# A change to a kernel

A Trainium2 kernel in raw Bass. Each change is traced through the code before it is run; then its result is given, and at the end why.

## The inputs

From the reference program:

~~~python
kernel_name = 'mk_conv_preact_d2_conv_nchw64_r2_a839ab'
~~~

The reference program's inputs, by name, type and shape:

~~~text
x: float32 [32, 32, 56, 56]
L0_conv_weight: float32 [32, 3136, 288]
L0_conv_bias: float32 [32, 3136]
L1_conv_W_emb: float32 [32, 32]
L1_conv_b_emb: float32 [32]
L1_conv_W_att: float32 [64, 1]
L1_conv_b_att: float32 [1]
L1_conv_W_conv: float32 [64, 32]
L1_conv_b_conv: float32 [32]
L1_conv_gamma: float32 [32]
L1_conv_beta: float32 [32]
~~~

## The kernel

This version passes the check below. Parts that the changes do not touch are left out, as marked.

~~~python
from contextlib import ExitStack
import concourse.bass as bass
from concourse import mybir
FP32 = mybir.dt.float32
U32 = mybir.dt.uint32
ALU = mybir.AluOpType
ACT = mybir.ActivationFunctionType
AX = mybir.AxisListType
BATCH, C, H, W = 32, 32, 56, 56
N = H * W
K = 3
IN_DIM = C * K * K
NEIGHBOURS = 16
P = 128
PER = P // C
# ... lines 16 to 18 left out
CH = 448
NCH = N // CH
QN = N // PER
QH = H // PER
ROWLEN = C + 2
TCOLS = 112
TSTEP = N // TCOLS
def gate(engine, sem, value, passed):
    engine.wait_ge(sem, value)
    engine.sem_inc(passed, 1)
def normalise_input(nc, x, xg):
    x_rows = x.rearrange("b c h w -> (b c) (h w)")
    with ExitStack() as stack:
        enter = stack.enter_context
        x_in = enter(nc.sbuf_tensor("x_in", [P, 2, N], FP32))
# ... lines 34 to 43 left out
        cleared = enter(nc.semaphore("n0_cleared"))
        chain = enter(nc.semaphore("n0_chain"))
# ... lines 46 to 57 left out
        def _(pool):
            with pool.Fori(0, GROUPS // 2) as i:
                for par in range(2):
                    g = i * 2 + par
                    pool.wait_ge(normed, g + 1)
                    pool.dma_start(x_in[:, par, :], x_rows[bass.ds(g * P, P), :]).then_inc(x_loaded[par], 16)
        @block.vector
        def _(dve):
            nc.vector.memset(padded[:], 0.0).then_inc(cleared, 1)
            nc.vector.memset(eps[:], EPS).then_inc(cleared, 1)
            nc.vector.memset(zero_row[:], 0.0).then_inc(cleared, 1)
            with dve.Fori(0, GROUPS // 2) as i:
                for par in range(2):
# ... lines 71 to 79 left out
                    nc.vector.scalar_tensor_tensor(shift[:, par:par + 1], moments[:, par, 0:1], -1.0, scale[:, par:par + 1],
                                                   ALU.mult, ALU.mult).then_inc(coef_ready, 1)
                    dve.sem_clear(chain)
        @block.scalar
        def _(act):
            act.sem_inc(normed, x_free_credit)
            act.wait_ge(cleared, 3)
# ... lines 87 to 96 left out
        def _(sp):
            for par in range(2):
                sp.sem_inc(stored[par], 16 * PER)
            sp.wait_ge(cleared, 3)
            sp.dma_start(xg[:, 0, :, :].rearrange("c b w -> c (b w)"), zero_row[:, :]).then_inc(border_stored, 16)
            sp.dma_start(xg[:, HP - 1, :, :].rearrange("c b w -> c (b w)"), zero_row[:, :]).then_inc(border_stored, 16)
            with sp.Fori(0, GROUPS // 2) as i:
                for par in range(2):
                    g = i * 2 + par
                    sp.wait_ge(normed, g + 1 + x_free_credit)
                    for j in range(PER):
                        sp.dma_start(xg[:, 1:1 + H, bass.ds(g * PER + j, 1), :].rearrange("c h b w -> c h (b w)"),
# ... lines 109 to 112 left out
def convolve(nc, weight, xg, conv):
    SLOTS = 4
    CHUNKS = W // (2 * SLOTS)
    KC = K * C
    with ExitStack() as stack:
        enter = stack.enter_context
        windows = enter(nc.sbuf_tensor("windows", [KC, 2, PER, BATCH * WP], FP32))
        w_in = enter(nc.sbuf_tensor("w_in", [P, 2, SLOTS, IN_DIM], FP32))
        w_turned = enter(nc.sbuf_tensor("w_turned", [KC, 4, K * P], FP32))
        conv_sb = enter(nc.sbuf_tensor("conv_sb", [P, BATCH, QN], FP32))
        ident = enter(nc.sbuf_tensor("ident_c", [P, P], FP32))
        w_ps = enter(nc.psum_tensor("w_ps", [P, 2, 512], FP32))
        conv_ps = enter(nc.psum_tensor("conv_ps", [P, 2, SLOTS, P], FP32))
# ... lines 126 to 135 left out
        passed = enter(nc.semaphore("c_passed"))
# ... lines 137 to 141 left out
        def each_half(engine, body):
            with engine.Fori(0, QH // 2) as t:
                for r in range(2):
                    row = t * 2 + r
                    body(row, None, None, r, None)
                    with engine.Fori(0, CHUNKS) as j:
                        for u in range(2):
                            body(row, (row * CHUNKS + j) * (2 * SLOTS) + u * SLOTS, j, r, u)
        @block.sync
        def _(sp):
            def body(row, before, j, r, u):
                if u is None:
                    sp.wait_ge(multiplied, row * W + W)
                    for k in range(K):
                        sp.dma_start(windows[k:KC:K, r, :, :],
                                     xg_rows[:, bass.ds(row + k, PER, QH), :]).then_inc(win_loaded[r], 16)
                    return
                sp.wait_ge(turned, before + SLOTS)
                for q in range(PER):
                    at = (row * W + j * (2 * SLOTS) + (u * SLOTS + q * QN)) * IN_DIM
                    sp.dma_start(w_in[C * q:C * (q + 1), u, :, :].rearrange("o s i -> o (s i)"),
                                 weight_rows[:, bass.ds(at, SLOTS * IN_DIM)]).then_inc(w_loaded[u], 16)
# ... lines 164 to 170 left out
        def _(pool):
            nc.gpsimd.memset(ident[:], 0.0).then_inc(ident_ready, 1)
            pool.wait_ge(ident_ready, 1)
            nc.gpsimd.affine_select(out=ident[:], in_=ident[:], compare_op=ALU.not_equal, fill=1.0, base=0,
                                    pattern=[[-1, P]], channel_multiplier=1).then_inc(ident_ready, 1)
        @block.tensor
        def _(pe):
# ... lines 178 to 180 left out
            def turn(before, s, u):
                pe.wait_ge(wt_ready, before + (s + 1))
                for k in range(K):
                    last = nc.tensor.transpose(w_ps[0:KC, s % 2, k * P:(k + 1) * P], w_in[:, u, s, k::K], ident[:])
                last.then_inc(turned, 1)
            def body(row, before, j, r, u):
                if u is None:
                    gate(pe, win_loaded[r], (row - r) * (8 * K) + 16 * K, passed)
                    return
                pe.wait_ge(w_loaded[u], (row * CHUNKS + j) * (16 * PER) + 16 * PER)
                turn(before, 0, u)
                pe.wait_ge(copied, (row * CHUNKS + j) * 2 + (u + 1))
                for s in range(SLOTS):
                    if s + 1 < SLOTS:
                        turn(before, s + 1, u)
                    pe.wait_ge(wt_ready, before + (s + 1 + WT_FREE))
                    for k in range(K):
                        x_k = windows[:, r, :, :].rearrange("p q (b w) -> p q b w", w=WP)[:, :, :, bass.ds(j * (2 * SLOTS) + (u * SLOTS + s + k), 1)]
                        last = nc.tensor.matmul(conv_ps[:, u, s, :], w_turned[:, s, k * P:(k + 1) * P], x_k,
                                                start=k == 0, stop=k == K - 1)
                    last.then_inc(multiplied, 1)
            each_half(pe, body)
        @block.scalar
        def _(act):
            act.sem_inc(wt_ready, WT_FREE)
            def body(row, before, j, r, u):
                if u is None:
                    return
                for s in range(SLOTS):
                    act.wait_ge(turned, before + (s + 1 + TURN_FREE))
                    act.wait_ge(multiplied, before + (s - SLOTS + 1 + MUL_FREE))
                    nc.scalar.activation(w_turned[:, s, :], w_ps[0:KC, s % 2, 0:K * P], ACT.Copy).then_inc(wt_ready, 1)
            each_half(act, body)
        @block.vector
        def _(dve):
            dve.sem_inc(copied, COPY_FREE)
            def body(row, before, j, r, u):
                if u is None:
                    return
                dve.wait_ge(multiplied, before + (SLOTS + MUL_FREE))
                for q in range(PER):
                    rows = slice(C * q, C * (q + 1))
                    last = nc.vector.tensor_copy(
                        conv_sb[rows, :, bass.ds(row * W + (j * (2 * SLOTS) + u * SLOTS), SLOTS)],
                        conv_ps[rows, u, :, C * q:C * q + BATCH].rearrange("p s b -> p b s"))
                last.then_inc(copied, 1)
            each_half(dve, body)
def prepare(nc, x, conv, bias, W_emb, W_att, feat, unit, base, half_sq, table):
    conv_rows, base_rows = conv.rearrange("b c n -> (b c) n"), base.rearrange("b c n -> (b c) n")
    x_rows = x.rearrange("b c h w -> (b c) (h w)")
    TBANK = 3
    TBANKS = -(-TSTEP // TBANK)
    TRING = 4
    TW = PER * ROWLEN
    STORES = 2 + 3 * PER
    with ExitStack() as stack:
        enter = stack.enter_context
        x1_sb = enter(nc.sbuf_tensor("x1_sb", [P, 2, N], FP32))
        x_sb = enter(nc.sbuf_tensor("x_sb", [P, 2, N], FP32))
        feat_sb = enter(nc.sbuf_tensor("feat_sb", [P, 2, N], FP32))
        unit_sb = enter(nc.sbuf_tensor("unit_sb", [P, 2, N], FP32))
        squares = enter(nc.sbuf_tensor("squares", [P, N], FP32))
        bias_sb = enter(nc.sbuf_tensor("bias_sb", [P, N], FP32))
        table_sb = enter(nc.sbuf_tensor("table_sb", [TCOLS, 2, PER, TSTEP, ROWLEN], FP32))
        half_sb = enter(nc.sbuf_tensor("half_sb", [PER, N], FP32))
# ... lines 246 to 249 left out
        to_table = enter(nc.sbuf_tensor("to_table", [P, PER, ROWLEN], FP32))
# ... lines 251 to 253 left out
        table_ps = enter(nc.psum_tensor("table_ps", [P, TRING, 512], FP32))
        const_loaded = enter(nc.semaphore("p_const"))
        cleared = enter(nc.semaphore("p_cleared"))
        shares_made = enter(nc.semaphore("p_shares"))
        const_ready = enter(nc.semaphore("p_ready"))
        chain = enter(nc.semaphore("p_chain"))
        chain_act = enter(nc.semaphore("p_chain_act"))
# ... lines 261 to 283 left out
        def _(sp):
            for par in range(2):
                sp.sem_inc(stored[par], 16 * STORES)
            for b in range(PER):
                sp.dma_start(bias_sb[C * b:C * (b + 1), :], bias[:, :]).then_inc(const_loaded, 16)
                with nc.allow_non_contiguous_dma(reason="a small weight"):
# ... lines 290 to 292 left out
            with sp.Fori(0, GROUPS // 2) as i:
                for par in range(2):
                    g = i * 2 + par
                    sp.wait_ge(feat_ready, g + 1)
                    for b in range(PER):
                        sp.dma_start(feat[:, bass.ds((g * PER + b) * N, N)], feat_sb[C * b:C * (b + 1), par, :]).then_inc(stored[par], 16)
                    sp.wait_ge(base_ready, g + 1)
                    sp.dma_start(base_rows[bass.ds(g * P, P), :], x_sb[:, par, :]).then_inc(stored[par], 16)
                    sp.wait_ge(unit_ready, g + 1)
                    for b in range(PER):
                        sp.dma_start(unit[:, bass.ds((g * PER + b) * N, N)], unit_sb[C * b:C * (b + 1), par, :]).then_inc(stored[par], 16)
                    sp.wait_ge(table_ready, g * TBANKS + (TBANKS + 1))
                    for b in range(PER):
                        sp.dma_start(table[bass.ds((g * PER + b) * N, N), :].rearrange("(p k) c -> p (k c)", k=TSTEP),
                                       table_sb[:, par, b, :, :].rearrange("p k c -> p (k c)")).then_inc(stored[par], 16)
                    sp.wait_ge(half_ready, g * 2 + 3)
                    sp.dma_start(half_sq[bass.ds(g * PER * N, PER * N)].rearrange("(b n) -> b n", n=N), half_sb[:, :]).then_inc(stored[par], 16)
# ... lines 310 to 312 left out
        def _(dve):
            nc.vector.memset(eps[:], EPS).then_inc(chain, 1)
            nc.vector.memset(halves[:], 0.0).then_inc(chain, 1)
            nc.vector.memset(to_table[:], 0.0).then_inc(cleared, 1)
# ... lines 317 to 320 left out
            dve.wait_ge(cleared, 2)
# ... lines 322 to 328 left out
            with dve.Fori(0, GROUPS // 2) as i:
                for par in range(2):
# ... lines 331 to 333 left out
                    nc.vector.tensor_tensor(x1_g, x1_g, x_sb[:, par, :], ALU.add).then_inc(chain, 1)
                    dve.wait_ge(chain, 1)
                    nc.vector.tensor_tensor(x1_g, x1_g, bias_sb[:, :], ALU.add).then_inc(chain, 1)
# ... lines 337 to 344 left out
                    nc.vector.scalar_tensor_tensor(col(par, shift), col(par, mean), -1.0, col(par, scale),
                                                   ALU.mult, ALU.mult).then_inc(coef_ready, 1)
# ... lines 347 to 359 left out
        def _(act):
            act.wait_ge(const_ready, 1)
            with act.Fori(0, GROUPS // 2) as i:
                for par in range(2):
# ... lines 364 to 371 left out
                    nc.scalar.activation(squares[:, :], feat_sb[:, par, :], ACT.Square,
                                         accum_out=col(par, sumsq)).then_inc(chain_act, 1)
# ... lines 374 to 376 left out
                    nc.scalar.activation(unit_sb[:, par, :], feat_sb[:, par, :], ACT.Copy,
# ... lines 378 to 384 left out
                    for c0, n in ((0, 4), (4, 3)):
                        act.wait_ge(half_made, g * NCH + (c0 + n + 1))
                        nc.scalar.activation(half_sb[:, c0 * CH:(c0 + n) * CH].rearrange("p (a b) -> p a b", b=CH),
                                             half_ps[0:PER, 0:n, 0:CH], ACT.Copy).then_inc(half_ready, 1)
                    act.sem_clear(chain_act)
        @block.tensor
        def _(pe):
# ... lines 392 to 395 left out
            with pe.Fori(0, GROUPS // 2) as i:
                for par in range(2):
                    g = i * 2 + par
                    pe.wait_ge(feat_ready, g + 1)
                    for t in range(TBANKS):
# ... lines 401 to 404 left out
                        for k in range(t * TBANK, min((t + 1) * TBANK, TSTEP)):
                            at = (k - t * TBANK) * TW
                            last = nc.tensor.matmul(table_ps[0:TCOLS, t % TRING, at:at + TW],
                                                    feat_sb[:, par, k::TSTEP], to_table[:].rearrange("p b c -> p (b c)"),
                                                    start=True, stop=True)
                        last.then_inc(table_made, 1)
                    pe.wait_ge(squares_ready, g + 1)
                    for c in range(NCH):
                        pe.wait_ge(half_ready, g * 2 + (1 if c < 4 else 2))
                        nc.tensor.matmul(half_ps[0:PER, c % 4, 0:CH], halves[:], squares[:, c * CH:(c + 1) * CH],
                                         start=True, stop=True).then_inc(half_made, 1)
        @block.gpsimd
        def _(pool):
            pool.sem_inc(half_ready, 1)
            pool.sem_inc(table_ready, 1)
            pool.wait_ge(cleared, 1)
            nc.gpsimd.affine_select(out=to_table[:, :, 0:C], in_=to_table[:, :, 0:C], compare_op=ALU.not_equal, fill=1.0,
                                    base=0, pattern=[[-C, PER], [-1, C]], channel_multiplier=1).then_inc(cleared, 1)
            with pool.Fori(0, GROUPS // 2) as i:
                for par in range(2):
                    g = i * 2 + par
                    pool.wait_ge(stored[par], (i + 1) * (16 * STORES))
                    pool.dma_start(x1_sb[:, par, :], conv_rows[bass.ds(g * P, P), :]).then_inc(loaded[par], 16)
                    pool.dma_start(x_sb[:, par, :], x_rows[bass.ds(g * P, P), :]).then_inc(loaded[par], 16)
                    pool.wait_ge(feat_ready, g + 1)
                    nc.gpsimd.tensor_tensor(x_sb[:, par, :], x1_sb[:, par, :], feat_sb[:, par, :], ALU.add).then_inc(base_ready, 1)
TILES = PER * N // P
HALF_TILES = TILES // 2
TAIL = N % P
FULL = N // P
TURN_LAG = 3
ATT_LAG = 2
PEEL = 4
def each_tile(engine, body, between=None):
    for half in range(2):
        first = half * HALF_TILES
        b = 2 * half
        for k in range(first, first + PEEL):
            body(k, k % 2, k // 2, b)
        if between is not None:
            between(half)
        for k0, count, batch in ((first + PEEL, FULL - PEEL, b), (first + FULL, 1, None), (first + FULL + 1, FULL, b + 1)):
            if batch is None:
                body(k0, k0 % 2, k0 // 2, (b, b + 1))
                continue
            with engine.Fori(0, count // 2) as i:
                for u in range(2):
                    k = k0 + u
                    body(i * 2 + k, k % 2, i + k // 2, batch)
def attend(nc, feat, unit, half_sq, table, W_emb, b_emb, W_att, b_att, W_conv, b_conv, y):
    BANK = 512
    BANKS = [(c, min(BANK, N - c)) for c in range(0, N, BANK)]
    NB = len(BANKS)
    LAST = NB * BANK
    KD = C + 2
    F0 = 64
# ... lines 461 to 466 stand in the diff
        queries = enter(nc.sbuf_tensor("queries", [KD, 2, P], FP32))
# ... lines 468 to 479 stand in the diff
        total = enter(nc.sbuf_tensor("total", [P, 2], FP32))
        inverse = enter(nc.sbuf_tensor("inverse", [P, 1], FP32))
        attn = enter(nc.sbuf_tensor("attn", [P, NEIGHBOURS], FP32))
        weighted = enter(nc.sbuf_tensor("weighted", [P, NEIGHBOURS, C], FP32))
        summed = enter(nc.sbuf_tensor("summed", [P, 2, C], FP32))
        y_sb = enter(nc.sbuf_tensor("y_sb", [C, 2, N], FP32))
        ident = enter(nc.sbuf_tensor("ident_a", [P, P], FP32))
        emb_bias = enter(nc.sbuf_tensor("emb_bias", [C + 1, 1], FP32))
        spread = enter(nc.sbuf_tensor("spread", [C + 1, P], FP32))
        att_own = enter(nc.sbuf_tensor("att_own", [C + 1, 1], FP32))
        att_other = enter(nc.sbuf_tensor("att_other", [C + 1, 1], FP32))
        att_bias = enter(nc.sbuf_tensor("att_bias", [P, 1], FP32))
        to_y = enter(nc.sbuf_tensor("to_y", [F0 + C, C], FP32))
        ps = enter(nc.psum_tensor("psum", [P, 8 * BANK], FP32))
        cleared = enter(nc.semaphore("a_cleared"))
        const_loaded = enter(nc.semaphore("a_const"))
        spread_ready = enter(nc.semaphore("a_spread"))
        bias_made = enter(nc.semaphore("a_bias"))
        const_ready = enter(nc.semaphore("a_ready"))
        ident_ready = enter(nc.semaphore("a_ident"))
        half0_loaded = enter(nc.semaphore("a_half0"))
        half1_loaded = enter(nc.semaphore("a_half1"))
        scored = enter(nc.semaphore("a_scored"))
        scores_in = enter(nc.semaphore("a_scores_in"))
# ... lines 504 to 509 stand in the diff
        pe_passed = enter(nc.semaphore("a_pe_passed"))
        dve_passed = enter(nc.semaphore("a_dve_passed"))
        near0a = enter(nc.semaphore("a_near0a"))
        near0b = enter(nc.semaphore("a_near0b"))
        near1a = enter(nc.semaphore("a_near1a"))
        near1b = enter(nc.semaphore("a_near1b"))
        logits_ready = enter(nc.semaphore("a_logits"))
        exp_ready = enter(nc.semaphore("a_exp"))
        summed_ready = enter(nc.semaphore("a_summed"))
        sums_turned = enter(nc.semaphore("a_turned"))
        sums_in = enter(nc.semaphore("a_sums_in"))
        y_made = enter(nc.semaphore("a_y_made"))
        y_in = enter(nc.semaphore("a_y_in"))
        y_stored0 = enter(nc.semaphore("a_y_stored0"))
        y_stored1 = enter(nc.semaphore("a_y_stored1"))
        chain = enter(nc.semaphore("a_chain"))
# ... lines 526 to 537 stand in the diff
                sp.dma_start(att_own[C:C + 1, :], b_att.rearrange("(k o) -> k o", o=1)).then_inc(const_loaded, 16)
                sp.dma_start(att_other[0:C, :], W_att[C:2 * C, :]).then_inc(const_loaded, 16)
                sp.dma_start(to_y[0:C, :], W_conv[0:C, :]).then_inc(const_loaded, 16)
                sp.dma_start(to_y[C:C + 1, :], b_conv.rearrange("(o k) -> o k", o=1)).then_inc(const_loaded, 16)
                sp.dma_start(to_y[F0:F0 + C, :], W_conv[C:2 * C, :]).then_inc(const_loaded, 16)
            def load_half(g, half):
                sp.wait_ge(y_made, g * YG + (half + 1) * (YG // 2))
                cols = slice(half * 2 * N, (half + 1) * 2 * N)
                at = bass.ds(g * COLS + half * 2 * N, 2 * N)
# ... lines 547 to 555 stand in the diff
                    sp.wait_ge(scored, tile * NB + (STAGE_FREE - NB))
                    sp.dma_start(queries[0:C, par, :], unit[:, bass.ds(tile * P, P)]).then_inc(staged[par], 16)
                    sp.dma_start(queries[C + 1:C + 2, par, :], half_sq_row[:, bass.ds(tile * P, P)]).then_inc(staged[par], 16)
                def between(half):
                    if half == 0:
                        load_half(g, 1)
                    elif not last:
                        load_half(g + 1, 0)
                each_tile(sp, body, between)
            load_half(0, 0)
            with sp.Fori(0, GROUPS - 1) as g:
                group(g, False)
# ... lines 568 to 583 stand in the diff
        def _(pe):
            pe.sem_inc(y_made, YG)
            pe.sem_inc(scored, STAGE_FREE)
            pe.wait_ge(const_loaded, 16 * 7)
            pe.wait_ge(spread_ready, 1)
            nc.tensor.matmul(ps[:, 0:1], spread[:], att_own[:], start=True, stop=False)
            nc.tensor.matmul(ps[:, 0:1], spread[:], att_other[:], start=False, stop=True).then_inc(bias_made, 1)
# ... lines 591 to 596 stand in the diff
                    pe.wait_ge(sums_in, tile + SUMS_FREE)
                    nc.tensor.transpose(ps[0:C, LAST:LAST + P], summed[:, par, :], ident[:]).then_inc(sums_turned, 1)
                def convolve_1x1(half):
                    turned = TILES if half else HALF_TILES + PEEL - TURN_LAG
                    pe.wait_ge(sums_in, g * TILES + (turned + SUMS_FREE))
                    for c in range(2 * NCH):
                        at = half * 2 * N + c * CH
                        pe.wait_ge(y_in, g * YG + (half * (YG // 2) + c + Y_FREE))
                        nc.tensor.matmul(ps[0:C, LAST:LAST + CH], to_y[:], hidden[:, at:at + CH],
                                         start=True, stop=True).then_inc(y_made, 1)
                    gate(pe, y_in, g * YG + ((half + 1) * (YG // 2) + Y_FREE), pe_passed)
                def body(k, par, pair, batch):
                    tile = g * TILES + k
                    if isinstance(k, int) and k in (0, HALF_TILES):
                        pe.wait_ge(half_loaded[k // HALF_TILES], g * (16 * LOADS) + 16 * LOADS)
                    pe.wait_ge(staged[par], (g * (TILES // 2) + pair) * 32 + 32)
                    parts = [(0, P, batch)] if isinstance(batch, int) else [(0, TAIL, batch[0]), (TAIL, P - TAIL, batch[1])]
                    for c, (at, width) in enumerate(BANKS):
                        gate(pe, scores_in, tile * NB + (c + 1), pe_passed)
                        for r0, rows, b in parts:
# ... lines 617 to 625 stand in the diff
        @block.scalar
        def _(act):
            act.sem_inc(scores_in, BANKS_FREE)
            act.sem_inc(sums_in, SUMS_FREE)
            act.sem_inc(y_in, Y_FREE)
            for par in range(2):
                act.sem_inc(y_stored[par], 16)
# ... lines 633 to 643 stand in the diff
                def store_y(half):
                    for b in range(2):
                        act.wait_ge(y_stored[b], g * 32 + (half + 1) * 16)
                        for c in range(NCH):
                            made = half * (YG // 2) + b * NCH + c + 1
                            act.wait_ge(y_made, g * YG + (made + YG))
                            nc.scalar.activation(y_sb[:, b, c * CH:(c + 1) * CH], ps[0:C, LAST:LAST + CH], ACT.Copy).then_inc(y_in, 1)
                        act.wait_ge(y_in, g * YG + (made + Y_FREE))
                        act.dma_start(y[bass.ds(g * PER + (2 * half + b), 1), :, :].rearrange("o c n -> (o c) n"),
                                      y_sb[:, b, :]).then_inc(y_stored[b], 16)
                def body(k, par, pair, batch):
                    tile = g * TILES + k
                    act.wait_ge(scores_free, tile + (SCORES_FREE - 1))
                    for c, (at, width) in enumerate(BANKS):
# ... lines 658 to 667 stand in the diff
        @block.vector
        def _(dve):
            dve.sem_inc(scores_free, SCORES_FREE)
            dve.sem_inc(near_free, NEAR_FREE)
            dve.sem_inc(sums_turned, SUMMED_FREE)
            for t, value in ((ident, 0.0), (emb_bias, 1.0), (att_own, 0.0), (att_other, 0.0), (to_y, 0.0)):
                nc.vector.memset(t[:], value).then_inc(cleared, 1)
            nc.vector.memset(spread[:], 1.0).then_inc(chain, 1)
            nc.vector.memset(queries[C:C + 2, :, :], -1.0).then_inc(cleared, 1)
# ... lines 677 to 682 stand in the diff
            columns = [(0, 0), (0, 1), (1, 1), (2, 2), (2, 3), (3, 3)]
# ... lines 684 to 690 stand in the diff
                steps = [0]
                def step(instruction):
                    instruction.then_inc(chain, 1)
                    steps[0] += 1
# ... lines 695 to 704 stand in the diff
                    dve.wait_ge(chain, n)
                    n = step(nc.vector.reduce_max(top[:], raw, AX.X))
                    dve.wait_ge(chain, n)
                    nc.vector.tensor_scalar(shifted, raw, top[:, 0:1], None, ALU.subtract).then_inc(logits_ready, 1)
                def sums(k, par):
                    tile = g * TILES + k
                    dve.wait_ge(exp_ready, tile + 1)
                    n = step(nc.vector.reciprocal(inverse[:], total[:, par:par + 1]))
                    dve.wait_ge(chain, n)
                    n = step(nc.vector.tensor_scalar(attn[:], expd[:, par, :], inverse[:, 0:1], None, ALU.mult))
                    dve.wait_ge(chain, n)
                    n = step(nc.vector.tensor_tensor(weighted[:], near[:, par, :, 0:C],
                                                     attn[:].rearrange("p (k o) -> p k o", o=1).to_broadcast([P, NEIGHBOURS, C]), ALU.mult))
                    dve.wait_ge(chain, n)
                    dve.sem_inc(near_free, 1)
                    dve.wait_ge(sums_turned, tile + (SUMMED_FREE - 1))
                    nc.vector.tensor_reduce(summed[:, par, :], weighted[:].rearrange("p k c -> p c k"), AX.X, ALU.add).then_inc(summed_ready, 1)
                def clear_chain():
                    dve.wait_ge(chain, steps[0])
                    dve.sem_clear(chain)
                    steps[0] = 0
                def body(k, par, pair, batch):
                    tile = g * TILES + k
                    lagged = not isinstance(k, int) or k >= ATT_LAG
# ... lines 729 to 762 stand in the diff
    base_rows = base.rearrange("b c n -> (b c) n")
    out_rows = out.rearrange("b c h w -> (b c) (h w)")
    with ExitStack() as stack:
        enter = stack.enter_context
        y_all = enter(nc.sbuf_tensor("y_all", [P, GROUPS, N], FP32))
        base_sb = enter(nc.sbuf_tensor("base_sb", [P, 4, N], FP32))
        stats = enter(nc.sbuf_tensor("stats_o", [P, GROUPS * NCH, 6], FP32))
        moments = enter(nc.sbuf_tensor("moments_o", [P, 2], FP32))
        small = enter(nc.sbuf_tensor("small_o", [P, 8], FP32))
        affine = enter(nc.sbuf_tensor("affine", [P, 2], FP32))
        average = enter(nc.sbuf_tensor("average", [P, P], FP32))
        average_ps = enter(nc.psum_tensor("average_ps", [P, 2], FP32))
        cleared = enter(nc.semaphore("o_cleared"))
        const_loaded = enter(nc.semaphore("o_const"))
        average_ready = enter(nc.semaphore("o_average"))
        chain = enter(nc.semaphore("o_chain"))
        averaged = enter(nc.semaphore("o_averaged"))
        std_ready = enter(nc.semaphore("o_std"))
        coef_ready = enter(nc.semaphore("o_coef"))
        relu_ready = enter(nc.semaphore("o_relu"))
        added = enter(nc.semaphore("o_added"))
        y_loaded = [enter(nc.semaphore(f"o_y{g}")) for g in range(GROUPS)]
        base_loaded = [enter(nc.semaphore(f"o_b{g}")) for g in range(GROUPS)]
        stored = [enter(nc.semaphore(f"o_s{g}")) for g in range(GROUPS)]
        block = enter(nc.Block())
        mean, second, dev, std, scale, shift, eps, var = range(8)
        def col(i):
            return small[:, i:i + 1]
        @block.sync
        def _(sp):
            for b in range(PER):
                for i, src in enumerate((gamma, beta)):
                    sp.dma_start(affine[C * b:C * (b + 1), i:i + 1], src.rearrange("(c o) -> c o", o=1)).then_inc(const_loaded, 16)
            for g in range(GROUPS):
                sp.dma_start(y_all[:, g, :], y_rows[g * P:(g + 1) * P, :]).then_inc(y_loaded[g], 16)
            for g in range(GROUPS):
                if g >= 4:
                    sp.wait_ge(stored[g - 4], 16)
                sp.dma_start(base_sb[:, g % 4, :], base_rows[g * P:(g + 1) * P, :]).then_inc(base_loaded[g], 16)
        @block.gpsimd
        def _(pool):
            nc.gpsimd.memset(average[:], 0.0).then_inc(average_ready, 1)
            for n, d in enumerate(range(1 - PER, PER)):
                pool.wait_ge(average_ready, n + 1)
                nc.gpsimd.affine_select(out=average[:], in_=average[:], compare_op=ALU.not_equal, fill=1.0 / PER,
                                        base=C * d, pattern=[[-1, P]], channel_multiplier=1).then_inc(average_ready, 1)
            for g in range(GROUPS):
                pool.wait_ge(added, g + 1)
                pool.dma_start(out_rows[g * P:(g + 1) * P, :], y_all[:, g, :]).then_inc(stored[g], 16)
            for g in range(GROUPS):
                pool.wait_ge(stored[g], 16)
        @block.vector
        def _(dve):
            steps = [0]
            def link(instruction):
                steps[0] += 1
                instruction.then_inc(chain, 1)
                dve.wait_ge(chain, steps[0])
            link(nc.vector.memset(col(eps), EPS))
            for g in range(GROUPS):
                dve.wait_ge(y_loaded[g], 16)
                for c in range(NCH):
                    nc.vector.bn_stats(stats[:, g * NCH + c, :], y_all[:, g, c * CH:(c + 1) * CH]).then_inc(chain, 1)
                    steps[0] += 1
            dve.wait_ge(chain, steps[0])
            link(nc.vector.bn_aggr(moments[:], stats[:].rearrange("p a b -> p (a b)")))
            dve.sem_inc(cleared, 1)
# ... lines 830 to 832 left out
            link(nc.vector.tensor_tensor(col(second), col(dev), col(dev), ALU.mult))
            link(nc.vector.tensor_tensor(col(second), col(second), moments[:, 1:2], ALU.add))
            dve.sem_inc(cleared, 1)
            dve.wait_ge(averaged, 2)
            link(nc.vector.tensor_copy(col(var), average_ps[:, 1:2]))
            dve.sem_inc(cleared, 1)
# ... lines 839 to 841 left out
            link(nc.vector.tensor_tensor(col(scale), col(scale), affine[:, 0:1], ALU.mult))
            link(nc.vector.tensor_tensor(col(shift), col(scale), col(mean), ALU.mult))
            link(nc.vector.tensor_tensor(col(shift), affine[:, 1:2], col(shift), ALU.subtract))
            dve.sem_inc(coef_ready, 1)
            for g in range(GROUPS):
                dve.wait_ge(relu_ready, g + 1)
                dve.wait_ge(base_loaded[g], 16)
                nc.vector.tensor_tensor(y_all[:, g, :], y_all[:, g, :], base_sb[:, g % 4, :], ALU.add).then_inc(added, 1)
        @block.tensor
        def _(pe):
            pe.wait_ge(average_ready, 2 * PER)
            pe.wait_ge(cleared, 1)
            nc.tensor.matmul(average_ps[:, 0:1], average[:], moments[:, 0:1], start=True, stop=True).then_inc(averaged, 1)
            pe.wait_ge(cleared, 2)
            nc.tensor.matmul(average_ps[:, 1:2], average[:], col(second), start=True, stop=True).then_inc(averaged, 1)
        @block.scalar
        def _(act):
            act.wait_ge(cleared, 3)
# ... lines 860 to 863 left out
def build(nc, x, weight, bias, W_emb, b_emb, W_att, b_att, W_conv, b_conv, gamma, beta, out):
    xg = nc.dram_tensor("xg", [C, HP, BATCH, WP], FP32).ap()
    conv, base, y = (nc.dram_tensor(name, [BATCH, C, N], FP32).ap() for name in ("conv", "base", "y"))
    feat, unit = (nc.dram_tensor(name, [C, BATCH * N], FP32).ap() for name in ("feat", "unit"))
    half_sq = nc.dram_tensor("half_sq", [BATCH * N], FP32).ap()
    table = nc.dram_tensor("table", [BATCH * N, ROWLEN], FP32).ap()
    normalise_input(nc, x, xg)
    convolve(nc, weight, xg, conv)
    prepare(nc, x, conv, bias, W_emb, W_att, feat, unit, base, half_sq, table)
    attend(nc, feat, unit, half_sq, table, W_emb, b_emb, W_att, b_att, W_conv, b_conv, y)
    normalise_output(nc, y, base, gamma, beta, out)
# ... lines 875 to 894 left out
~~~

## The check

Each version is built for the chip and then run in the instruction-level simulator with its race detector on. The run must end, and the outputs must be finite and agree with the reference within bounds. A version can fail by a data race, a semaphore race, a deadlock, NaN or inf, wrong values, a read of memory that it has not written, or a refusal by the build. The simulator fills memory that was never written with NaN and refuses most reads of bytes that still belong to an earlier tile.

## Change 1, to the kernel above

~~~diff
--- before.py
+++ after.py
@@ -461,6 +461,10 @@
     LOADS = 4
     COLS = PER * N
     H8 = NEIGHBOURS // 2
+    PART = 224
+    PARTS = N // PART
+    PASSED = NEIGHBOURS
+    FLAG = LAST + BANK - 1
     NEVER = -3.0e38
     with ExitStack() as stack:
         enter = stack.enter_context
@@ -468,12 +472,21 @@
         points = enter(nc.sbuf_tensor("points", [KD, COLS], FP32))
         hidden = enter(nc.sbuf_tensor("hidden", [F0 + C, COLS], FP32))
         scores = enter(nc.sbuf_tensor("scores", [P, 2, N], FP32))
-        best = enter(nc.sbuf_tensor("best", [P, 2, NEIGHBOURS], FP32))
-        place = enter(nc.sbuf_tensor("place", [P, 2, NEIGHBOURS], U32))
+        found = enter(nc.sbuf_tensor("found", [P, PARTS, H8], FP32))
+        rest = enter(nc.sbuf_tensor("rest", [P, PARTS * H8], FP32))
+        best = enter(nc.sbuf_tensor("best", [P, NEIGHBOURS + 1], FP32))
+        doubt = enter(nc.sbuf_tensor("doubt", [P, 2], FP32))
+        ones = enter(nc.sbuf_tensor("ones", [P, 1], FP32))
+        doubts = enter(nc.sbuf_tensor("doubts", [1, 1], U32))
+        place = enter(nc.sbuf_tensor("place", [P, NEIGHBOURS], U32))
+        found_row = enter(nc.sbuf_tensor("found_row", [P, NEIGHBOURS], FP32))
+        swap = enter(nc.sbuf_tensor("swap", [P, NEIGHBOURS], FP32))
+        own_row = enter(nc.sbuf_tensor("own_row", [P, TILES], FP32))
+        own_number = enter(nc.sbuf_tensor("own_number", [P, TILES], U32))
         row = enter(nc.sbuf_tensor("row", [P, 2, NEIGHBOURS], U32))
         first_row = enter(nc.sbuf_tensor("first_row", [P, 6], FP32))
         near = enter(nc.sbuf_tensor("near", [P, 2, NEIGHBOURS, ROWLEN], FP32))
-        share = enter(nc.sbuf_tensor("share", [P, TILES], FP32))
+        own = enter(nc.sbuf_tensor("own", [P, TILES, ROWLEN], FP32))
         logit = enter(nc.sbuf_tensor("logit", [P, 2, 2, NEIGHBOURS], FP32))
         top = enter(nc.sbuf_tensor("top", [P, 1], FP32))
         expd = enter(nc.sbuf_tensor("expd", [P, 2, NEIGHBOURS], FP32))
@@ -504,6 +517,11 @@
         staged0 = enter(nc.semaphore("a_staged0"))
         staged1 = enter(nc.semaphore("a_staged1"))
         scores_free = enter(nc.semaphore("a_scores_free"))
+        doubt_ready = enter(nc.semaphore("a_doubt"))
+        doubts_made = enter(nc.semaphore("a_doubts_made"))
+        doubts_in = enter(nc.semaphore("a_doubts_in"))
+        own_in = enter(nc.semaphore("a_own_in"))
+        numbered = enter(nc.semaphore("a_numbered"))
         rows_ready = enter(nc.semaphore("a_rows_ready"))
         near_free = enter(nc.semaphore("a_near_free"))
         pool_passed = enter(nc.semaphore("a_pool_passed"))
@@ -526,12 +544,12 @@
         block = enter(nc.Block())
         half_loaded, near_in, y_stored = [half0_loaded, half1_loaded], [(near0a, near0b), (near1a, near1b)], [y_stored0, y_stored1]
         staged = [staged0, staged1]
-        STAGE_FREE, SCORES_FREE, BANKS_FREE, NEAR_FREE, SUMMED_FREE, SUMS_FREE, Y_FREE = 2 * NB, 2, NB, 2, 2, 1, 1
+        STAGE_FREE, SCORES_FREE, BANKS_FREE, NEAR_FREE, SUMMED_FREE, SUMS_FREE, Y_FREE = 2 * NB, 2, NB, 2, 2, 3, 1
         YG = PER * NCH
         half_sq_row = half_sq.rearrange("(o n) -> o n", o=1)
         @block.sync
         def _(sp):
-            sp.wait_ge(cleared, 8)
+            sp.wait_ge(cleared, 9)
             with nc.allow_non_contiguous_dma(reason="a few small weights"):
                 sp.dma_start(emb_bias[0:C, :], b_emb.rearrange("(k o) -> k o", o=1)).then_inc(const_loaded, 16)
                 sp.dma_start(att_own[0:C, :], W_att[0:C, :]).then_inc(const_loaded, 16)
@@ -547,9 +565,9 @@
                 sp.dma_start(points[0:C, cols], unit[:, at]).then_inc(half_loaded[half], 16)
                 sp.dma_start(hidden[0:C, cols], feat[:, at]).then_inc(half_loaded[half], 16)
                 sp.dma_start(points[C:C + 1, cols], half_sq_row[:, at]).then_inc(half_loaded[half], 16)
-                with nc.allow_non_contiguous_dma(reason="one number of each table row"):
-                    sp.dma_start(share[:, half * HALF_TILES:(half + 1) * HALF_TILES],
-                                 table[at, C + 1].rearrange("(k p) -> p k", p=P)).then_inc(half_loaded[half], 16)
+                with nc.allow_non_contiguous_dma(reason="a table row for each partition"):
+                    sp.dma_start(own[:, half * HALF_TILES:(half + 1) * HALF_TILES, :],
+                                 table[at, :].rearrange("(k p) c -> p k c", p=P)).then_inc(half_loaded[half], 16)
             def group(g, last):
                 def body(k, par, pair, batch):
                     tile = g * TILES + k
@@ -568,16 +586,16 @@
             group(GROUPS - 1, True)
         @block.gpsimd
         def _(pool):
-            pool.wait_ge(cleared, 8)
+            nc.gpsimd.iota(own_number[:], [[P, TILES]], base=0, channel_multiplier=1).then_inc(numbered, 1)
+            pool.wait_ge(cleared, 9)
             nc.gpsimd.affine_select(out=ident[:], in_=ident[:], compare_op=ALU.not_equal, fill=1.0, base=0,
                                     pattern=[[-1, P]], channel_multiplier=1).then_inc(ident_ready, 1)
             with pool.Fori(0, GROUPS * TILES // 2) as i:
                 for par in range(2):
                     tile = i * 2 + par
                     pool.wait_ge(near_free, tile + 1)
-                    for j in range(NEIGHBOURS):
-                        if j % H8 == 0:
-                            gate(pool, rows_ready, tile * 2 + (j // H8 + 1), pool_passed)
+                    gate(pool, rows_ready, tile + 1, pool_passed)
+                    for j in range(1, NEIGHBOURS):
                         pool.indirect_dma_start(near[:, par, j, :], None, table[:, :],
                                                 bass.IndirectOffsetOnAxis(ap=row[:, par, j:j + 1], axis=0)).then_inc(near_in[par][j // H8], 16)
         @block.tensor
@@ -591,6 +609,14 @@
             pe.wait_ge(const_ready, 1)
             pe.wait_ge(ident_ready, 1)
             with pe.Fori(0, GROUPS) as g:
+                def add_doubts(k, par):
+                    tile = g * TILES + k
+                    gate(pe, doubt_ready, tile + 1, pe_passed)
+                    gate(pe, sums_in, tile + (SUMS_FREE - 2), pe_passed)
+                    for i in range(2):
+                        last = nc.tensor.matmul(ps[0:1, FLAG:FLAG + 1], ones[:], doubt[:, i:i + 1], start=i == 0, stop=i == 1)
+                    last.then_inc(doubts_made, 1)
+                    gate(pe, doubts_in, tile + 1, pe_passed)
                 def turn(k, par):
                     tile = g * TILES + k
                     pe.wait_ge(summed_ready, tile + 1)
@@ -617,9 +643,12 @@
                             last = nc.tensor.matmul(ps[r0:r0 + rows, at:at + width], queries[:, par, r0:r0 + rows],
                                                     points[:, b * N + at:b * N + at + width], start=True, stop=True)
                         last.then_inc(scored, 1)
+                    if not isinstance(k, int) or k >= 1:
+                        add_doubts(k - 1, 1 - par)
                     if not isinstance(k, int) or k >= TURN_LAG:
                         turn(k - TURN_LAG, (par + TURN_LAG) % 2)
                 each_tile(pe, body, lambda half: convolve_1x1(0) if half else None)
+                add_doubts(TILES - 1, (TILES - 1) % 2)
                 for k in range(TILES - TURN_LAG, TILES):
                     turn(k, k % 2)
                 convolve_1x1(1)
@@ -633,11 +662,18 @@
             act.wait_ge(bias_made, 1)
             nc.scalar.activation(att_bias[:], ps[:, 0:1], ACT.Copy).then_inc(const_ready, 1)
             with act.Fori(0, GROUPS) as g:
+                def copy_doubts(k):
+                    act.wait_ge(doubts_made, g * TILES + k + 1)
+                    nc.scalar.activation(doubts[:], ps[0:1, FLAG:FLAG + 1], ACT.Copy).then_inc(doubts_in, 1)
+                def copy_own(k, par):
+                    act.wait_ge(near_free, g * TILES + k + 1)
+                    nc.scalar.activation(near[:, par, 0:1, :], own[:, bass.ds(k, 1), :], ACT.Copy).then_inc(own_in, 1)
+                def exponentiate(k, par):
+                    act.wait_ge(logits_ready, g * TILES + k + 1)
+                    nc.scalar.activation(expd[:, par, :], logit[:, par, 1, :], ACT.Exp,
+                                         accum_out=total[:, par:par + 1]).then_inc(exp_ready, 1)
                 def finish(k, par):
                     tile = g * TILES + k
-                    act.wait_ge(logits_ready, tile + 1)
-                    nc.scalar.activation(expd[:, par, :], logit[:, par, 1, :], ACT.Exp,
-                                         accum_out=total[:, par:par + 1]).then_inc(exp_ready, 1)
                     act.wait_ge(sums_turned, tile + (1 + SUMMED_FREE))
                     nc.scalar.activation(hidden[F0:F0 + C, bass.ds(k * P, P)], ps[0:C, LAST:LAST + P],
                                          ACT.Copy).then_inc(sums_in, 1)
@@ -658,10 +694,21 @@
                         act.wait_ge(scored, tile * NB + (c + 1 + STAGE_FREE))
                         nc.scalar.activation(scores[:, par, at:at + width], ps[:, at:at + width], ACT.Copy).then_inc(scores_in, 1)
                     if not isinstance(k, int) or k >= TURN_LAG:
+                        exponentiate(k - TURN_LAG, (par + TURN_LAG) % 2)
+                    if not isinstance(k, int) or k >= 1:
+                        copy_doubts(k - 1)
+                    if not isinstance(k, int) or k >= TURN_LAG:
                         finish(k - TURN_LAG, (par + TURN_LAG) % 2)
+                    if not isinstance(k, int) or k >= 1:
+                        copy_own(k - 1, 1 - par)
                 each_tile(act, body, lambda half: store_y(0) if half else None)
                 for k in range(TILES - TURN_LAG, TILES):
+                    exponentiate(k, k % 2)
+                    if k == TILES - TURN_LAG:
+                        copy_doubts(TILES - 1)
                     finish(k, k % 2)
+                    if k == TILES - TURN_LAG:
+                        copy_own(TILES - 1, (TILES - 1) % 2)
                 store_y(1)
             for b in range(2):
                 act.wait_ge(y_stored[b], 16 + 32 * GROUPS)
@@ -677,6 +724,7 @@
             nc.vector.memset(points[C:C + 2, :], -1.0).then_inc(cleared, 1)
             nc.vector.memset(hidden[C:F0, :], 1.0).then_inc(cleared, 1)
             dve.wait_ge(const_loaded, 16 * 7)
+            nc.vector.memset(ones[:], 1.0).then_inc(cleared, 1)
             dve.wait_ge(chain, 1)
             nc.vector.tensor_scalar(spread[:], spread[:], emb_bias[:, 0:1], None, ALU.mult).then_inc(spread_ready, 1)
             dve.sem_clear(chain)
@@ -684,7 +732,9 @@
             for i, (low, high) in enumerate(columns):
                 nc.vector.memset(first_row[0:TAIL, i:i + 1], float(low * N)).then_inc(chain, 1)
                 nc.vector.memset(first_row[TAIL:P, i:i + 1], float(high * N)).then_inc(chain, 1)
-            dve.wait_ge(chain, 2 * len(columns))
+            dve.wait_ge(numbered, 1)
+            nc.vector.tensor_copy(own_row[:], own_number[:]).then_inc(chain, 1)
+            dve.wait_ge(chain, 2 * len(columns) + 1)
             dve.sem_clear(chain)
             dve.wait_ge(const_ready, 1)
             with dve.Fori(0, GROUPS) as g:
@@ -695,10 +745,11 @@
                     return steps[0]
                 def logits(k, par, pair):
                     tile = g * TILES + k
-                    for part in near_in[par]:
-                        dve.wait_ge(part, (g * (TILES // 2) + pair + 1) * (16 * H8))
+                    for part, count in zip(near_in[par], (H8 - 1, H8)):
+                        dve.wait_ge(part, (g * (TILES // 2) + pair + 1) * (16 * count))
+                    dve.wait_ge(own_in, tile + 1)
                     raw, shifted = logit[:, par, 0, :], logit[:, par, 1, :]
-                    n = step(nc.vector.tensor_scalar(raw, near[:, par, :, C], share[:, bass.ds(k, 1)], att_bias[:, 0:1],
+                    n = step(nc.vector.tensor_scalar(raw, near[:, par, :, C], own[:, bass.ds(k, 1), C + 1], att_bias[:, 0:1],
                                                       ALU.add, ALU.add))
                     dve.wait_ge(chain, n)
                     n = step(nc.vector.scalar_tensor_tensor(raw, raw, 0.1, raw, ALU.mult, ALU.max))
@@ -729,34 +780,55 @@
                     column = columns.index((batch, batch) if isinstance(batch, int) else batch)
                     s = scores[:, par, :]
                     gate(dve, scores_in, tile * NB + (NB + BANKS_FREE), dve_passed)
-                    n = step(nc.vector.max(best[:, par, 0:H8], s))
+                    for c in range(PARTS):
+                        n = step(nc.vector.max(found[:, c, :], s[:, c * PART:(c + 1) * PART]))
                     if lagged:
                         logits(k - ATT_LAG, par, pair - 1)
-                    dve.wait_ge(chain, n)
-                    n = step(nc.vector.max_index(place[:, par, 0:H8], best[:, par, 0:H8], s))
-                    dve.wait_ge(chain, n)
-                    nc.vector.tensor_scalar(row[:, par, 0:H8], place[:, par, 0:H8], first_row[:, column:column + 1], None,
-                                            ALU.add).then_inc(rows_ready, 1)
+                    found_all = found[:].rearrange("p a b -> p (a b)")
+                    dve.wait_ge(chain, n)
+                    n = step(nc.vector.max(best[:, 0:H8], found_all))
+                    dve.wait_ge(chain, n)
+                    n = step(nc.vector.match_replace(rest[:], best[:, 0:H8], found_all, NEVER))
+                    dve.wait_ge(chain, n)
+                    step(nc.vector.reduce_max(best[:, PASSED:PASSED + 1], found[:, :, H8 - 1], AX.X))
+                    n = step(nc.vector.max(best[:, H8:NEIGHBOURS], rest[:]))
+                    dve.wait_ge(chain, n)
+                    nc.vector.tensor_tensor(doubt[:], best[:, H8::H8], best[:, H8 - 1:NEIGHBOURS:H8], ALU.is_ge).then_inc(doubt_ready, 1)
+                    step(nc.vector.max_index(place[:, 0:H8], best[:, 0:H8], s))
                     if lagged:
                         sums(k - ATT_LAG, par)
-                    n = step(nc.vector.match_replace(s, best[:, par, 0:H8], s, NEVER))
-                    dve.wait_ge(chain, n)
-                    n = step(nc.vector.max(best[:, par, H8:], s))
-                    dve.wait_ge(chain, n)
-                    n = step(nc.vector.max_index(place[:, par, H8:], best[:, par, H8:], s))
-                    dve.wait_ge(chain, n)
+                    before = steps[0]
+                    gate(dve, doubts_in, tile + 1, dve_passed)
+                    in_doubt = dve.value_load(doubts[0:1, 0:1], min_val=0, max_val=2 * P)
+                    dve.wait_ge(chain, before)
+                    with dve.If(in_doubt > 0):
+                        nc.vector.match_replace(s, best[:, 0:H8], s, NEVER).then_inc(chain, 1)
+                        dve.wait_ge(chain, before + 1)
+                        nc.vector.max(best[:, H8:NEIGHBOURS], s).then_inc(chain, 1)
+                        dve.wait_ge(chain, before + 2)
+                        nc.vector.max_index(place[:, H8:], best[:, H8:NEIGHBOURS], s).then_inc(chain, 1)
+                    with dve.Else():
+                        nc.vector.max_index(place[:, H8:], best[:, H8:NEIGHBOURS], s).then_inc(chain, 3)
+                    steps[0] += 3
+                    dve.wait_ge(chain, steps[0])
                     dve.sem_inc(scores_free, 1)
-                    nc.vector.tensor_scalar(row[:, par, H8:], place[:, par, H8:], first_row[:, column:column + 1], None,
-                                            ALU.add).then_inc(rows_ready, 1)
+                    n = step(nc.vector.tensor_scalar(found_row[:], place[:], first_row[:, column:column + 1], None, ALU.add))
+                    dve.wait_ge(chain, n)
+                    n = step(nc.vector.tensor_scalar(swap[:], found_row[:], -1.0, found_row[:, 0:1], ALU.mult, ALU.add))
+                    dve.wait_ge(chain, n)
+                    n = step(nc.vector.scalar_tensor_tensor(swap[:], found_row[:], own_row[:, bass.ds(k, 1)], swap[:],
+                                                            ALU.is_equal, ALU.mult))
+                    dve.wait_ge(chain, n)
+                    nc.vector.tensor_tensor(row[:, par, :], found_row[:], swap[:], ALU.add).then_inc(rows_ready, 1)
                     clear_chain()
                 each_tile(dve, body)
                 for k in range(TILES - ATT_LAG, TILES):
                     logits(k, k % 2, k // 2)
                     sums(k, k % 2)
                 dve.wait_ge(chain, steps[0])
-                dve.wait_ge(rows_ready, g * (2 * TILES) + 2 * TILES)
-                nc.vector.tensor_scalar(first_row[:], first_row[:], float(PER * N), None, ALU.add).then_inc(chain, 1)
-                steps[0] += 1
+                dve.wait_ge(rows_ready, g * TILES + TILES)
+                for rows in (first_row, own_row):
+                    step(nc.vector.tensor_scalar(rows[:], rows[:], float(PER * N), None, ALU.add))
                 clear_chain()
 def normalise_output(nc, y, base, gamma, beta, out):
     y_rows = y.rearrange("b c n -> (b c) n")
~~~

### Trace

1. The diff in order.
   - It adds constants PART=224, PARTS=3136/224=14, PASSED=16 and FLAG=3584+511=4095, which is the last column of PSUM bank 7.
   - It adds SBUF tensors `found`, `rest`, `doubt`, `ones`, `doubts`, `found_row`, `swap`, `own_row`, `own_number` and `own`. `best` becomes [P,17] and `place` becomes [P,16], both single-buffered. `share` goes.
   - It adds semaphores `doubt_ready`, `doubts_made`, `doubts_in`, `own_in` and `numbered`.
   - SUMS_FREE goes from 1 to 3. The sync wait on `cleared` goes from 8 to 9.
   - The fourth load of each half now brings whole table rows into `own`.
   - Pool: `iota`, `cleared` 9, one `rows_ready` gate per tile, 15 gathers.
   - PE: `add_doubts`. ACT: `copy_doubts`, `copy_own`, and `exponentiate` split out of `finish`.
   - DVE: memset of `ones` counted on `cleared`, the `own_row` copy, the search by parts, an If/Else, the swap, and the group-end update.

2. Are the `sums_in` counts still right with SUMS_FREE=3? `turn` for tile t waits t+3 with 3 given up front, so t finishes, as before. `add_doubts(k-1)` waits (k-1)+1=k, so k-3 finishes, tiles 0..k-4. The last transpose issued before it is `turn(k-4)` in body k-1. At the group end, `add_doubts(97)` needs finishes through 94, and `turn(94)` was the last one. Bank 7 is therefore not being read when FLAG is written.

3. Can ACT read FLAG while PE writes bank 7 again? `gate(pe, doubts_in, tile + 1, pe_passed)` follows the two matmuls and closes this before `turn` or `convolve_1x1`. The pair uses start on the first and stop on the second with nothing between, so the zero-region clear does no harm.

4. Does the steady loop cycle? PE body k scores tile k, then waits for `doubt` of k-1. DVE body k-1 emits that before `sums(k-3)`. `sums(k-3)` waits for `exponentiate(k-3)`, which ACT body k runs before `copy_doubts(k-1)`, using logits already made in DVE body k-1. `finish(k-3)` needs `turn(k-3)`, issued after `add_doubts(k-1)`. `copy_own(k-1)` needs `near_free` of k, meaning `sums` through k-3. Each wait points backwards. In the tail, `exponentiate(95)`, `copy_doubts(97)`, `finish(95)`, `copy_own(97)` keep the same order.

5. Gather counts: j=1..7 gives 7 on the first semaphore and j=8..15 gives 8 on the second, matching `(H8 - 1, H8)`. `rows_ready` rises once per tile, matching tile+1 and the group-end g*98+98. `row[:, par]` is rewritten after `logits(k-2)` has waited for its gathers.

6. Is `own` overwritten early? Half 0 of the next group waits for `y_made` from `convolve_1x1(0)`. That waits for finishes 0..49, which rest on logits 0..49 and so on `own_in` for those tiles. The reload is ordered behind both readers.

7. Search values: `best[:, 8::8]` is columns 8 and 16, and `best[:, 7:16:8]` is 7 and 15. Doubt is raised on a tie across the boundary, or when some part's eighth value reaches the sixteenth best. The fallback then searches all of `s`. The swap puts `found_row[0]` where the own row stood, and slot 0 gets the own row from `copy_own`. Both branches add 3 to `chain`. The increment of 3 on one compute instruction is less certain: the Trainium skill's overview says compute semaphores increment by 1, and no printed line shows what the builder does with 3.

8. Startup: who supplies the ninth `cleared`? In `attend`, the five-tensor memset loop gives 5 (`ident`, `emb_bias`, `att_own`, `att_other`, `to_y`). Then `queries`, `points` and `hidden` give 3, making 8. `spread` counts on `chain`. The ninth is `nc.vector.memset(ones[:], 1.0).then_inc(cleared, 1)`.

9. Where does that memset stand on the DVE queue? The order is `memset(hidden...)`, then `dve.wait_ge(const_loaded, 16 * 7)`, then the `ones` memset. DVE must see `const_loaded`=112 before it issues the ninth increment.

10. Who raises `const_loaded`? Seven DMAs do: `emb_bias`, two into `att_own`, `att_other`, three into `to_y`, giving 7*16=112. All are on the sync queue, and all come after `sp.wait_ge(cleared, 9)`. With `cleared`=8, sync issues none of them and `const_loaded` stays 0.

11. Could another engine supply the missing count? Pool does `iota` on `numbered`, then waits on `cleared` 9 itself. PE raises `y_made` and `scored`, then waits on `const_loaded` 112. ACT raises its credits and waits on `bias_made`, which needs PE. None of them increments `a_cleared` or `a_const` in printed lines. The ACT and PE preambles only wait further down the same chain.

12. Could DVE run the memset past its wait? The queue is in order and the wait is a separate earlier instruction, so the memset is not reached. Sync waits for DVE's ninth increment, and DVE waits for sync's loads. The passing code asked for 8, all issued before DVE's wait, so it had no such cycle.

13. Weighing: the cycle is certain on every schedule and comes at the start of `attend`, before any tile, gather, doubt flag or branch. The steady loop, bank 7 sharing and the swap all close. The increment by 3 remains a smaller risk of refusal at build. The forecast is a deadlock between the sync and vector queues over `a_cleared` and `a_const`.

Verdict before the run: it deadlocks (chance of passing: 2 in 100).

### Result

The version deadlocked.

~~~text
DeadlockException: Deadlock detected!
simulate(): machine quiescent with 8 timeline(s) still parked — deadlock:
  Core 0: DVE waits for SP, SP waits for DVE.
  The program has branches, so an instruction said to be still to come may never run.
  Core 0: DVE is stuck at I-5069 (Memset, kernel.py:727): a_const (Sem146) is 0 and must be >= 112. SP I-1871 (DMACopy, kernel.py:554) would add 16, but SP is stuck at it; 6 more instructions would add to it.
  Core 0: SP is stuck at I-1871 (DMACopy, kernel.py:554): a_cleared (Sem145) is 8 and must be >= 9. DVE I-5069 (Memset, kernel.py:727) would add 1, but DVE is stuck at it.
  Core 0: PL is stuck at I-2395 (RegisterMove, just before kernel.py:591): a_cleared (Sem145) is 8 and must be >= 9. DVE I-5069 (Memset, kernel.py:727) would add 1, but DVE is stuck at it.
  Core 0: PE is stuck at I-2510 (EventSemaphore, just before kernel.py:607): a_const (Sem146) is 0 and must be >= 112. SP I-1871 (DMACopy, kernel.py:554) would add 16, but SP is stuck at it; 6 more instructions would add to it.
  Core 0: ACT is stuck at I-3850 (Activation, kernel.py:663): a_bias (Sem148) is 0 and must be >= 1. PE I-2512 (Matmult, kernel.py:608) would add 1, but comes 2 instructions after I-2510, where PE is stuck.
~~~

## Trying a fix

Steps 8 to 12 found this fault: the `ones` memset, kernel.py:727, needs `a_const` at 112 while it is 0; SP, at line 554, needs `a_cleared` at 9 while it is 8. The memset must precede DVE's wait, since other engines' waits want `ones` covered.

~~~diff
--- before.py
+++ after.py
@@ -724,6 +724,6 @@
             nc.vector.memset(points[C:C + 2, :], -1.0).then_inc(cleared, 1)
             nc.vector.memset(hidden[C:F0, :], 1.0).then_inc(cleared, 1)
+            nc.vector.memset(ones[:], 1.0).then_inc(cleared, 1)
             dve.wait_ge(const_loaded, 16 * 7)
-            nc.vector.memset(ones[:], 1.0).then_inc(cleared, 1)
             dve.wait_ge(chain, 1)
             nc.vector.tensor_scalar(spread[:], spread[:], emb_bias[:, 0:1], None, ALU.mult).then_inc(spread_ready, 1)
~~~

All nine increments of `cleared` now come before DVE's wait, so sync can issue its seven loads and bring `const_loaded` to 112. The count and the space stay as they were. The deadlock hid every tile of `attend`. The increment of `chain` by 3 evidently got through the build, but its run, the branch and the bank 7 sharing are still untested. The traced waits there close, so a pass is likely. Chance of passing: 85 in 100.

The patched version passed the check.

The pass confirms that the cycle at start-up is gone and that the rest of `attend`, which the deadlock had hidden, satisfies the check; the patched version was not run on a chip. The patch cures the fault and gives up no part of the change. "other engines' waits want `ones` covered" is too wide: only PE reads `ones`, and its `const_loaded` wait covers the write through SP's wait for 9.

## Why change 1 failed

The deciding rule comes from the code and the message: an increment that another queue's wait needs must not sit behind a wait that depends on work standing after that wait on the other queue. Before the change SP asked for 8, and all 8 increments came before the DVE wait. A chip would hang too, since the Trainium skill's page on debugging hangs names an unsatisfiable set of semaphore waits as a cause; not run.

The trace in hindsight. The forecast of the trace was right. Steps 8 to 10 and 12 decided it, and step 11 traced the other queues to the same chain. Step 7 left open whether the builder accepts `then_inc(chain, 3)`; the patched version still has that line, so build and simulator accept it, while its behaviour on a chip is not run. The steady loop, the sharing of bank 7 and the swap, which steps 2 to 7 found sound, are also unchanged in the patched version.

To carry over. When a change raises the count that a wait asks for, find the instruction that supplies the extra increment and check that no earlier wait on its queue depends on work behind that raised wait.
